# A change to a kernel

A Trainium2 kernel in raw Bass. Each change is traced through the code before it is run; then its result is given, and at the end why.

## The inputs

From the reference program:

~~~python
kernel_name = 'mk_early_fusion_embed_d1_tok_img512_r4_985651'
~~~

The reference program's inputs, by name, type and shape:

~~~text
x: float32 [4, 512, 64, 2]
x_txt: int32 [4, 77]
mask_BS_f1_0: float32 [4, 77]
L0_tok_w1: float32 [64, 8]
L0_tok_w2: float32 [64, 8]
L0_tok_w3: float32 [64, 64]
L0_tok_w4: float32 [64, 8]
L0_tok_w5: float32 [64, 8]
L0_tok_w6: float32 [64, 64]
L0_tok_w7: float32 [64, 8]
L0_tok_w8: float32 [64, 8]
L0_tok_w9: float32 [64, 64]
L0_tok_w10: float32 [64, 8]
L0_tok_w11: float32 [64, 8]
L0_tok_w12: float32 [64, 64]
L0_tok_alpha: float32 [1]
L0_tok_gamma: float32 [1]
L0_txt_item_emb: float32 [100001, 128]
L0_txt_pos_emb: float32 [200, 128]
L0_txt_Wq: float32 [4, 128, 128]
L0_txt_bq: float32 [4, 128]
L0_txt_Wk: float32 [4, 128, 128]
L0_txt_bk: float32 [4, 128]
L0_txt_Wv: float32 [4, 128, 128]
L0_txt_bv: float32 [4, 128]
L0_txt_Wo: float32 [4, 128, 128]
L0_txt_bo: float32 [4, 128]
L0_txt_ln1_g: float32 [4, 128]
L0_txt_ln1_b: float32 [4, 128]
L0_txt_ln2_g: float32 [4, 128]
L0_txt_ln2_b: float32 [4, 128]
L0_txt_W1: float32 [4, 128, 512]
L0_txt_b1: float32 [4, 512]
L0_txt_W2: float32 [4, 512, 128]
L0_txt_b2: float32 [4, 128]
L0_txt_lnf_g: float32 [128]
L0_txt_lnf_b: float32 [128]
L0_attn_W_q: float32 [128, 128]
L0_attn_W_k: float32 [128, 128]
L0_attn_W_v: float32 [512, 128]
L0_attn_W_out: float32 [128, 512]
L0_ffn_ln_g: float32 [128]
L0_ffn_ln_b: float32 [128]
L0_ffn_Wq: float32 [128, 128]
L0_ffn_Wk: float32 [128, 128]
L0_ffn_Wv: float32 [128, 128]
L0_ffn_Wo: float32 [128, 128]
L0_ffn_qn_g: float32 [64]
L0_ffn_kn_g: float32 [64]
L0_ffn_gate_W: float32 [128, 8]
L0_ffn_gate_b: float32 [8]
L0_ffn_W1: float32 [8, 128, 512]
L0_ffn_b1: float32 [8, 512]
L0_ffn_W2: float32 [8, 512, 128]
L0_ffn_b2: float32 [8, 128]
~~~

## The kernel

This version passes the check below. Parts that the changes do not touch are left out, as marked.

~~~python
from contextlib import ExitStack
import concourse.bass as bass
from concourse import mybir
F32 = mybir.dt.float32
F32R = mybir.dt.float32r
BF16 = mybir.dt.bfloat16
I32 = mybir.dt.int32
U32 = mybir.dt.uint32
ALU = mybir.AluOpType
ACT = mybir.ActivationFunctionType
AX = mybir.AxisListType
P = 128
BATCH, TOK, CH = 4, 512, 64
TXT = 77
D = 2 * CH
TT = TOK // P
TILES = TT + 1
T = TOK + TXT
ROWS = [P] * TT + [TXT]
# ... lines 20 to 24 left out
KT = FF // P
LH, LD, LV = 8, 16, 64
LVA = LV + 1
FH, FD = 2, 64
E, EF = 8, 512
EK = EF // P
PAIRS = BATCH // 2
POS = BATCH * T
TILES_ALL = BATCH * TILES
TXT_ROWS = [min(P, BATCH * TXT - r) for r in range(0, BATCH * TXT, P)]
GT = BATCH * TT + len(TXT_ROWS)
# ... lines 36 to 43 left out
def fusion_kernel(nc, A, out):
    ctx = ExitStack()
    with ctx:
        def sb(name, shape, dt=F32):
            return ctx.enter_context(nc.sbuf_tensor(name, shape, dt))
        def sem(name):
            return ctx.enter_context(nc.semaphore(name))
# ... lines 51 to 57 stand in the diff
            for n, c in names:
                VEC[n] = at
                at += c
            NVEC.append(at)
        seq = sb("seq", [P, BATCH * TILES, D])
        ident = sb("ident", [P, P])
# ... lines 64 to 70 left out
        vrow_f = sb("vrow_f", [NVEC[1], D])
        vcol_f = sb("vcol_f", [P, NVEC[1]])
# ... lines 73 to 90 left out
        w_lT = sb("w_lT", [P, 6 * P])
        w_loT = sb("w_loT", [P, 4, D])
        ones = sb("ones", [P, T])
        causal01 = sb("causal01", [P, P])
        w_fqkv = sb("w_fqkv", [P, 3 * D])
# ... lines 96 to 110 stand in the diff
            return first_half.enter_context(nc.sbuf_tensor(name, shape, dt))
        x_in = sb1("x_in", [P, TT, D])
        w_qk_in = sb1("w_qk_in", [P, 2, 4, DQ])
        w_qk = sb1("w_qk", [P, 2, 4, 32])
        low_sel = sb1("low_sel", [P, 2, 4])
        low_rows = sb1("low_rows", [P, 2])
        q_high = sb1("q_high", [P, TOK], F32R)
        k_high = sb1("k_high", [P, TOK], F32R)
        w_tv = sb1("w_tv", [P, 4 * CH])
        xT = sb1("xT", [P, TOK])
        qT = sb1("qT", [P, TOK], F32R)
        kT = sb1("kT", [P, TOK], F32R)
        v_tok = sb1("v_tok", [P, TT, 4 * CH])
        prob = sb1("prob", [P, 2, TOK])
        probT = sb1("probT", [P, 2, TOK])
# ... lines 126 to 164 left out
        first_half.close()
# ... lines 166 to 168 left out
        linear_part = ExitStack()
        def sb2(name, shape, dt=F32):
            return linear_part.enter_context(nc.sbuf_tensor(name, shape, dt))
# ... lines 172 to 178 left out
        lden = sb2("lden", [P, 2, TILES, LH])
        lrexp = sb2("lrexp", [P, 2, TILES, LH, LD])
        lqbd = sb2("lqbd", [P, 2, LH, P])
        la = sb2("la", [P, 2, LH, P])
# ... lines 183 to 192 stand in the diff
        CHUNKS = [(0, 3), (3, TILES)]
        BANK_LQ, BANK_LTXT, BANK_LK, BANK_LV = 0, 1, 2, 3
        COL_LK, COL_LQ = P, 2 * P
        TILE_ORDER = [3, 4, 2, 1, 0]
        FU = 2 * FH * TILES
        qkv = sb3("qkv", [P, 2, TILES, 3 * D])
        sq = sb3("sq", [P, 2, TILES, 2 * D])
        ss = sb3("ss", [P, 2, TILES, 2 * FH])
        ssr = sb3("ssr", [P, 2, TILES, 2 * FH])
# ... lines 202 to 209 left out
        foT = sb3("foT", [P, 2, T])
        attention_part.close()
        hid = sb("hid", [P, 4, TOK])
        hid_h = sb("hid_h", [P, 2, EK, TOK], F32R)
# ... lines 214 to 221 stand in the diff
            return psf[0:rows_, first * 512:first * 512 + width]
        S = {}
        for n in ("""const_pool x_loaded qk_weights qk_repeated qk_high params txt_ids txt_embed params_later setup_psum setup_done
                  proj_full xT_ready q_ready k_ready va_ready vb_ready
# ... lines 226 to 229 left out
                  tx_f1 tx_g tx_f2 seq_tok
                  block_params l_weights e_loaded e_high e_split l_wT l_wT_done
                  stat_tok rstd_lin stat_h rstd_h
                  la_norm la_normT la_hT la_qk la_min la_exp la_feat la_vfull la_vdone la_qz la_den la_rden la_rT la_q
# ... lines 234 to 242 stand in the diff
        AT_VALUES = [6, 7, 8, 9]
        AT_CTX_TURN, AT_OUT, AT_NORM2, AT_TURN2, AT_UP, AT_DOWN = 10, 11, 12, 15, 16, 17
        AT_SPLIT = 13
        HALF = HEADS * TXT // 2
# ... lines 247 to 252 left out
        block = ctx.enter_context(nc.Block())
        def nth(turn, per_turn, k):
            return turn * per_turn + k
        def add_bias(pool, rows_, l):
            pool.tensor_tensor(tx_res[:, :, :], tx[:, :, :],
                               rows_[:, bass.ds(l, 1), :].broadcast_to([TXT, BATCH, D]), ALU.add).then_inc(S["tx_resid"], 1)
        @block.sync
        def _(sp):
# ... lines 261 to 263 left out
            sp.dma_start(x_in[:, :, :], A["x"][0].rearrange("(t p) c s -> p t (c s)", p=P)).then_inc(S["x_loaded"], 16)
            sp.dma_start(tok_idx[:, :], A["x_txt"].rearrange("b s -> s b"), allow_slow_non_contiguous=True).then_inc(S["txt_ids"], 16)
            sp.wait_ge(S["const_pool"], 1)
            for name, chan, a in tokw:
                sp.dma_start(w_qk_in[chan:D:2, 0, a, :], A[f"L0_tok_{name}"]).then_inc(S["qk_weights"], 16)
            for name, chan, a in tokk:
                sp.dma_start(w_qk_in[chan:D:2, 1, a, :], A[f"L0_tok_{name}"]).then_inc(S["qk_weights"], 16)
            for name, chan, a in tokv:
                sp.dma_start(w_tv[chan:D:2, CH * a:CH * (a + 1)], A[f"L0_tok_{name}"]).then_inc(S["qk_weights"], 16)
            def param(dst, src):
                sp.dma_start(dst, src).then_inc(S["params"], 16)
            param(mix[:, 0:1], A["L0_tok_alpha"].partition_broadcast(P))
            param(mix[:, 1:2], A["L0_tok_gamma"].partition_broadcast(P))
            for n, src in (("bq", "txt_bq"), ("bk", "txt_bk"), ("g1", "txt_ln1_g"), ("c1", "txt_ln1_b"),
                           ("g2", "txt_ln2_g"), ("c2", "txt_ln2_b")):
                param(vrow[VEC[n]:VEC[n] + LAYERS, :], A[f"L0_{src}"])
            param(vrow[VEC["b1"]:VEC["b1"] + LAYERS * KT, :], A["L0_txt_b1"].rearrange("l (j p) -> (l j) p", p=P))
            param(pos[:, :], A["L0_txt_pos_emb"][0:TXT, :])
            param(padrow[:, :, :], A["mask_BS_f1_0"].partition_broadcast(TXT))
            def later(dst, src):
                sp.dma_start(dst, src).then_inc(S["params_later"], 16)
            later(bv_r[:, :, :], A["L0_txt_bv"].partition_broadcast(TXT))
            later(bo_r[:, :, :], A["L0_txt_bo"].partition_broadcast(TXT))
            later(b2_r[:, :, :], A["L0_txt_b2"].partition_broadcast(TXT))
            later(lnf_g[:, :], A["L0_txt_lnf_g"].partition_broadcast(TXT))
            later(lnf_b[:, :], A["L0_txt_lnf_b"].partition_broadcast(TXT))
            def layer_weights(l, first=False):
                for dst, src, loaded, used, per in (
# ... lines 292 to 297 left out
                    if not first:
                        sp.wait_ge(S[used], l * per)
                    t = A[f"L0_txt_{src}"]
# ... lines 301 to 303 left out
                    sp.dma_start(dst, s).then_inc(S[loaded], 16)
            layer_weights(0, first=True)
            def expert_weights(t):
                for k in range(2):
                    sp.dma_start(w1_raw[:, k, :], A["L0_ffn_W1"][2 * t + k, :, :]).then_inc(S["e_loaded"], 16)
            expert_weights(0)
            with sp.Fori(1, BATCH) as b:
                sp.wait_ge(S["proj_full"], nth(b, 5, -4))
                sp.dma_start(x_in[:, :, :], A["x"][b, :, :, :].rearrange("(t p) c s -> p t (c s)", p=P)).then_inc(S["x_loaded"], 16)
                layer_weights(b)
                sp.wait_ge(S["e_split"], b)
                expert_weights(b)
            def load(signal, dst, src):
                sp.dma_start(dst, src).then_inc(S[signal], 16)
# ... lines 318 to 323 stand in the diff
            for k, n in enumerate(("q", "k")):
                load("l_weights", w_lraw[:, k, :], A[f"L0_attn_W_{n}"])
            load("l_weights", w_lraw[:, 2:6, :], A["L0_attn_W_v"].rearrange("(j p) n -> p j n", p=P))
            load("l_weights", w_loraw[:, :], A["L0_attn_W_out"])
            for k, n in enumerate(("q", "k", "v")):
                load("block_params", w_fqkv[:, k * D:(k + 1) * D], A[f"L0_ffn_W{n}"])
            for e in range(E):
                load("block_params", w2_e[:, e * EK:(e + 1) * EK, :], A["L0_ffn_W2"][e].rearrange("(j p) n -> p j n", p=P))
# ... lines 332 to 345 stand in the diff
            sp.wait_ge(S["stored"], 16 * (BATCH + len(TXT_PIECES)))
        @block.gpsimd
        def _(pool):
            pool.memset(w_qk_in[:, :, :, :], 0.0)
            pool.memset(w_tv[:, :], 0.0)
            pool.memset(ident[:, :], 0.0)
            pool.drain().then_inc(S["const_pool"], 1)
            pool.affine_select(out=ident[:, :], in_=ident[:, :], compare_op=ALU.not_equal, fill=1.0,
# ... lines 354 to 357 left out
            for k, low in enumerate((2 * DQ, DQ)):
# ... lines 359 to 361 left out
            for k, low in enumerate((2 * DQ, DQ)):
# ... lines 363 to 374 left out
            for b in range(BATCH):
                pool.indirect_dma_start(
                    out=tx[:, b, :], out_offset=None, in_=A["L0_txt_item_emb"],
                    in_offset=bass.IndirectOffsetOnAxis(ap=tok_idx[:, b:b + 1].bitcast(U32), axis=0),
# ... lines 379 to 397 left out
            def rstd_txt(turn, k):
                pool.wait_ge(S["tx_stat"], nth(turn, 2, k))
                pool.tensor_tensor(tx_ve[:, :], tx_mv[:, :, 1], eps[0:TXT, 0:BATCH], ALU.add)
                pool.drain()
                pool.tensor_tensor(tx_rs[:, :], tx_ve[:, :], neghalf[0:TXT, 0:BATCH], ALU.pow).then_inc(S["tx_rstd"], 1)
            def deviations(tiles, n):
                pool.tensor_tensor(va_l[:, tiles], mv_l[:, tiles, 1], eps[:, 0:n], ALU.add)
                pool.tensor_tensor(nb_l[:, tiles], mv_l[:, tiles, 0], minus[:, 0:n], ALU.mult)
# ... lines 406 to 408 left out
                pool.tensor_tensor(nb_l[:, tiles], nb_l[:, tiles], rs_l[:, tiles], ALU.mult).then_inc(S["rstd_lin"], 1)
# ... lines 410 to 412 left out
            with pool.Fori(0, LAYERS) as l:
# ... lines 414 to 417 left out
                experts = bass.ds(2 * l, 2)
                pool.tensor_tensor(w1_l[:, experts, :], w1_raw[:, :, :], w1_h[:, experts, :].bitcast(F32), ALU.subtract).then_inc(S["e_split"], 1)
                pool.wait_ge(S["stat_tok"], nth(l, 1, 1))
                tiles = bass.ds(l * TILES, TT)
# ... lines 422 to 425 left out
            with pool.Fori(0, PAIRS) as p:
                for i in range(TILES):
                    for s in range(2):
# ... lines 429 to 433 left out
                        pool.tensor_tensor(lqbd[:, s, :, 0:r], lq[:, s, i * P:i * P + r].unsqueeze(1).broadcast_to([P, LH, r]),
                                           hmask[:, :].unsqueeze(2).broadcast_to([P, LH, r]), ALU.mult).then_inc(S["la_qbd"], 1)
                pool.wait_ge(S["stat_h"], nth(p, 1, 1))
                tiles = bass.ds(p * 2 * TILES, 2 * TILES)
                pool.tensor_tensor(va_f[:, tiles], mv_f[:, tiles, 1], eps[:, 0:2 * TILES], ALU.add)
# ... lines 439 to 441 left out
                pool.tensor_tensor(vb_f[:, tiles], rs_f[:, tiles], rs_f[:, tiles], ALU.mult)
                pool.drain()
                pool.tensor_tensor(vb_f[:, tiles], vb_f[:, tiles], mv_f[:, tiles, 1], ALU.mult)
                pool.drain()
                pool.tensor_tensor(vb_f[:, tiles], vb_f[:, tiles], eps[:, 0:2 * TILES], ALU.add)
                pool.drain()
                pool.tensor_tensor(va_f[:, tiles], vb_f[:, tiles], neghalf[:, 0:2 * TILES], ALU.pow)
                pool.drain()
                pool.tensor_tensor(rs_f[:, tiles], rs_f[:, tiles], va_f[:, tiles], ALU.mult)
# ... lines 451 to 457 stand in the diff
                        pool.wait_ge(S["fa_ss"], nth(p, 2 * TILES, 2 * (t1 - 1) + s + 1))
                        pool.tensor_tensor(ss[:, s, t0:t1, :], ss[:, s, t0:t1, :], tiny[:, 0:4 * (t1 - t0)].rearrange("p (t h) -> p t h", h=4), ALU.add)
                        pool.drain()
                        pool.tensor_tensor(ssr[:, s, t0:t1, :], ss[:, s, t0:t1, :], neghalf[:, 0:4 * (t1 - t0)].rearrange("p (t h) -> p t h", h=4), ALU.pow).then_inc(S["fa_rs"], 1)
                half = bass.ds(p * (E * EK // 2), E * EK // 2)
                pool.tensor_copy(w2_h[:, half, :], w2_e[:, half, :])
                pool.drain()
                pool.tensor_tensor(w2_l[:, half, :], w2_e[:, half, :], w2_h[:, half, :].bitcast(F32), ALU.subtract).then_inc(S["w2_split"], 1)
                for s in range(2):
                    pool.wait_ge(S["y_high"], nth(p, 2, s + 1))
                    for cols in (bass.ds((2 * p + s) * TOK, TOK), bass.ds(BATCH * TOK + (2 * p + s) * TXT, TXT)):
                        op = pool.tensor_tensor(y_l[:, cols], y_all[:, cols], y_h[:, cols].bitcast(F32), ALU.subtract)
                    op.then_inc(S["y_split"], 1)
        @block.tensor
        def _(pe):
            def transpose(dst, src, rows_in):
                return pe.transpose(dst, src, ident[0:rows_in, 0:rows_in])
# ... lines 475 to 479 left out
            def tok_project_qk(b):
                pe.wait_ge(S["xT_ready"], nth(b, 1, 1))
                for k, bank in enumerate((BANK_Q, BANK_K)):
# ... lines 483 to 629 left out
            pe.wait_ge(S["params"], 16 * N_PARAMS)
            transpose(ps[:, 7, 0:NVEC[0]], vrow[:, :], NVEC[0]).then_inc(S["setup_psum"], 1)
            pe.wait_ge(S["setup_done"], 1)
            with pe.Fori(0, BATCH - 1) as t:
# ... lines 634 to 640 stand in the diff
                transpose(ps[:, 2, k * P:(k + 1) * P], w_loraw[:, k * P:(k + 1) * P], P)
            transpose(ps[:, 3, 0:NVEC[1]], vrow_f[:, :], NVEC[1]).then_inc(S["l_wT"], 1)
            pe.wait_ge(S["l_wT_done"], 1)
            pe.wait_ge(S["tx_norm"], 2 * LAYERS + 1)
            def wide(bank, lhsT, rhs, width=T):
                pe.matmul(banks(bank, 512), lhsT, rhs[:, 0:512], start=True, stop=True)
                return pe.matmul(ps[:, bank + 1, 0:width - 512], lhsT, rhs[:, 512:width], start=True, stop=True)
# ... lines 648 to 687 left out
            with pe.Fori(0, PAIRS) as p:
# ... lines 689 to 693 left out
                for s in range(2):
                    pe.wait_ge(S["la_hT"], nth(p, 4, s + 1))
                    for w, bank in ((w_key, BANK_LK), (w_query, BANK_LQ)):
                        pe.matmul(ps[:, 4 * s + bank, :], w, sT[:, s, 0:TOK], start=True, stop=True).then_inc(S["la_qk"], 1)
                for i in range(TILES):
# ... lines 699 to 706 left out
                    if i == 3:
                        for s in range(2):
                            pe.wait_ge(S["la_hT"], nth(p, 4, s + 3))
                            for w, col in ((w_key, COL_LK), (w_query, COL_LQ)):
                                pe.matmul(ps[:, 4 * s + BANK_LTXT, col:col + TXT], w, sT[:, s, TOK:T], start=True, stop=True).then_inc(S["la_qk"], 1)
# ... lines 712 to 738 left out
                        la_outputs(p, s, i)
                    if i < TT:
                        for s in range(2):
                            la_state(p, s, i)
# ... lines 743 to 749 stand in the diff
                r, width = ROWS[i], min((i + 1) * P, T)
                if n >= 2:
                    pe.wait_ge(S["fa_exp"], nth(p, FU, n - 1))
                lhsT = fq[h * FD:(h + 1) * FD, s, i * P:i * P + r]
                for c, w in ((0, min(width, 512)), (512, width - 512)):
# ... lines 755 to 785 left out
            with pe.Fori(0, PAIRS) as p:
# ... lines 787 to 798 left out
                for g, (t0, t1) in enumerate(CHUNKS):
                    for s in range(2):
                        pe.wait_ge(S["fa_norm"], nth(p, 4, 2 * g + s + 1))
                        for part in range(2):
                            for i in range(t0, t1):
                                r = ROWS[i]
                                c0 = (4 * s + 2 * part) * 512 + i * P
                                mm = transpose(psf[:, c0:c0 + r], qkv[0:r, s, i, part * D:(part + 1) * D], r)
# ... lines 807 to 820 left out
            pe.wait_ge(S["y_done"], BATCH + 2)
            pe.wait_ge(S["e_split"], BATCH)
            for j, r in enumerate([P] * (BATCH * TT) + TXT_ROWS):
                mm = pe.matmul(ps[0:r, 7, j * E:(j + 1) * E], y_all[:, j * P:j * P + r], w_gate[:, :], start=True, stop=True)
# ... lines 825 to 830 stand in the diff
                    for f in range(EK):
                        n = e * EK + f
                        if n >= 4:
                            pe.wait_ge(S["up_done"], nth(c, E * EK, n - 3))
# ... lines 835 to 846 stand in the diff
                        for k, (w, h) in enumerate(((w2_h, hid_h), (w2_l, hid_h), (w2_h, hid_l))):
                            mm = pe.matmul(ps[:, 4 + (e + 1) % 2, 0:width], w[:, e * EK + f, :], h[:, e % 2, f, 0:width],
# ... lines 849 to 880 stand in the diff
                experts(c, [P] * TT, bass.ds(c * TOK, TOK))
            experts(BATCH, TXT_ROWS, slice(BATCH * TOK, POS))
            turn_back(BATCH, TXT_ROWS)
        @block.vector
        def _(dve):
            def one(buffer, k):
                return buffer[:, bass.ds(k, 1), :].rearrange("p a d -> p (a d)")
            def seq_at(k):
                return one(seq, k)
# ... lines 890 to 892 left out
            dve.memset(seq[:, :, :], 0.0)
            def tok_queries_keys(b):
                for k, (dst, high, bank, ready) in enumerate(((qT, q_high, BANK_Q, "q_ready"), (kT, k_high, BANK_K, "k_ready"))):
                    dve.wait_ge(S["qk_high"], nth(b, 2, k + 1))
                    dve.scalar_tensor_tensor(dst[:, :], high[:, :].bitcast(F32), low_rows[:, k:k + 1], ps[:, bank, :],
                                             ALU.mult, ALU.add).then_inc(S[ready], 1)
# ... lines 899 to 904 left out
            def tok_out(b, n):
# ... lines 906 to 909 left out
                if a % 2 == 0:
                    dve.tensor_scalar(intra[:, s, :], o, rsum[:, n:n + 1], mix[:, s:s + 1], ALU.mult, ALU.mult).then_inc(S["out_done"], 1)
                else:
                    dst = seq[:, bass.ds(b * TILES + i, 1), s * CH:(s + 1) * CH]
                    dve.scalar_tensor_tensor(dst, o.unsqueeze(1), rsum[:, n:n + 1], intra[:, s, :].unsqueeze(1), ALU.mult, ALU.add).then_inc(S["out_done"], 1)
# ... lines 915 to 921 left out
            def normalise(l, k):
                dve.wait_ge(S["tx_rstd"], nth(l, 2, k))
                for b in range(BATCH):
                    mm = dve.tensor_scalar(tx_n[:, b, :], tx[:, b, :], tx_mv[:, b, 0:1], tx_rs[:, b:b + 1], ALU.subtract, ALU.mult)
                mm.then_inc(S["tx_norm"], 1)
            def scale_turned(l, k, g, c):
                dve.wait_ge(S["tx_normT"], nth(l, 2, k))
                dve.tensor_scalar(hT[:, :], ps[:, BANK_TX, 0:SEQ4], vcol[:, bass.ds(VEC[g] + l, 1)], vcol[:, bass.ds(VEC[c] + l, 1)],
                                  ALU.mult, ALU.add).then_inc(S["tx_hT"], 1)
            def txt_kbd(l, b):
                dve.scalar_tensor_tensor(
                    kbd[:, b, :].rearrange("p (h t) -> p h t", h=HEADS),
                    ps[:, BANK_TK, b * TXT:(b + 1) * TXT].unsqueeze(1).broadcast_to([P, HEADS, TXT]),
                    vcol[:, bass.ds(VEC["bk"] + l, 1)],
                    hmask[:, :].unsqueeze(2).broadcast_to([P, HEADS, TXT]), ALU.add, ALU.mult).then_inc(S["tx_kbd"], 1)
# ... lines 937 to 943 left out
            def txt_shift(l, b):
# ... lines 945 to 948 left out
                dve.tensor_tensor(ts[:, b, :].rearrange("p (g h t) -> p g h t", g=2, h=HEADS // 2), scores,
                                  tnm[:, b, :].rearrange("p (g h) -> p g h", g=2).unsqueeze(3).broadcast_to([TXT, 2, HEADS // 2, TXT]),
                                  ALU.add).then_inc(S["tx_shift"], 1)
            def txt_context(l, b):
# ... lines 953 to 956 left out
                dve.tensor_tensor(tctx[:, b, :].rearrange("p (h d) -> p h d", h=HEADS), o[:, :, 0:HD],
                                  trs[:, b, :].unsqueeze(2).broadcast_to([TXT, HEADS, HD]), ALU.mult).then_inc(S["tx_ctx"], 1)
# ... lines 959 to 965 left out
            def first_loop_turn(t, last=False):
                for n in range(UNITS + 2):
# ... lines 968 to 992 left out
                    if n == AT_SPLIT:
                        dve.wait_ge(S["e_loaded"], nth(t, 32, 32))
                        dve.tensor_copy(w1_h[:, bass.ds(2 * t, 2), :], w1_raw[:, :, :]).then_inc(S["e_high"], 1)
# ... lines 996 to 1009 left out
                dve.tensor_copy(mv_l[:, bass.ds(t * TILES, TT), :], mv5[:, 0:TT, :]).then_inc(S["stat_tok"], 1)
# ... lines 1011 to 1049 left out
            def la_features(p, s, text):
# ... lines 1051 to 1056 left out
                for k, part in enumerate((lt1, lt2)):
                    dve.wait_ge(S["la_qk"], nth(p, 8, k0 + (2 if text else k + 1)))
                    dve.tensor_scalar(part[:, s, cols], src[k], 0.0, None, ALU.min).then_inc(S["la_min"], 1)
                for k, (part, feat) in enumerate(((lt1, lk), (lt2, lq))):
                    dve.wait_ge(S["la_exp"], nth(p, 8, k0 + k + 1))
                    dve.scalar_tensor_tensor(feat[:, s, cols], src[k], 0.0, part[:, s, cols], ALU.max, ALU.add).then_inc(S["la_feat"], 1)
            def la_running(p):
                dve.drain()
                for s in range(2):
                    dve.tensor_tensor_scan(lz[:, s, 0:T], ones[:, :], lk[:, s, :], 0.0, ALU.mult, ALU.add)
                dve.drain()
                for s in range(2):
                    dve.tensor_tensor(lz[:, s, 0:T], lz[:, s, 0:T], lq[:, s, :], ALU.mult).then_inc(S["la_qz"], 1)
            def la_reciprocal(p, s):
# ... lines 1071 to 1076 left out
                dve.tensor_copy(lrexp[:, s, :, :, :], den.unsqueeze(3).broadcast_to([P, TILES, LH, LD])).then_inc(S["la_rden"], 1)
            def la_mask(p, s, i):
# ... lines 1079 to 1081 left out
                dve.tensor_tensor(la[0:r, s, :, 0:r].rearrange("p (g h) t -> p g h t", g=2),
                                  ps[0:r, bank:bank + 2, 0:4 * r].rearrange("p g (h t) -> p g h t", h=4),
                                  causal01[0:r, 0:r].unsqueeze(1).unsqueeze(1).broadcast_to([r, 2, 4, r]),
                                  ALU.mult).then_inc(S["la_masked"], 1)
            def la_keep_state(p, s, i):
                dve.wait_ge(S["la_state"], nth(p, 2 * TT, 2 * i + s + 1))
                dve.tensor_tensor(lsbd[:, s, :].rearrange("p (h v) -> p h v", h=LH), ps[:, 4 * s + 1, :].rearrange("p (h v) -> p h v", h=LH),
                                  hmask[:, :].unsqueeze(2).broadcast_to([P, LH, LV]), ALU.mult).then_inc(S["la_sbd"], 1)
            def la_residual(p, s, i):
                r = ROWS[i]
                dve.wait_ge(S["la_y"], nth(p, 2 * TILES, 2 * i + s + 1))
                at_ = seq[0:r, bass.ds((2 * p + s) * TILES + i, 1), :]
                dve.tensor_tensor(at_, ps[0:r, 4 * s, 0:D].unsqueeze(1), at_, ALU.add).then_inc(S["seq_tile"], 1)
            with dve.Fori(0, PAIRS) as p:
# ... lines 1096 to 1101 left out
                for s in range(2):
                    dve.wait_ge(S["la_rT"], nth(p, 2, s + 1))
                    dve.tensor_tensor(lq[:, s, :], banks(4 * s + 2, T), lq[:, s, :], ALU.mult).then_inc(S["la_q"], 1)
# ... lines 1105 to 1121 left out
                    dve.bn_stats(st5[:, s, TT, :], seq_at((2 * p + s) * TILES + TT))
                dve.drain()
                for s in range(2):
                    for i in range(TILES):
# ... lines 1126 to 1132 stand in the diff
            dve.drain()
            units = [(i, h, s) for i in TILE_ORDER for h in range(FH) for s in range(2)]
            def rowmax(p, n):
                i, h, s = units[n]
                r, width = ROWS[i], min((i + 1) * P, T)
                dve.wait_ge(S["fa_s"], nth(p, FU, n + 1))
                dve.tensor_reduce(fnm[0:r, n:n + 1], banks(4 * s, width, r), AX.X, ALU.max, negate=True).then_inc(S["fa_max"], 1)
            def scale(p, n):
                i, h, s = units[n]
                r, width = ROWS[i], min((i + 1) * P, T)
# ... lines 1143 to 1147 left out
                dve.tensor_scalar(fpn[0:r, s, 0:width], fp[0:r, s, 0:width], frs[0:r, n:n + 1], None, ALU.mult).then_inc(S["fa_pn"], 1)
# ... lines 1149 to 1159 left out
            with dve.Fori(0, PAIRS) as p:
                for s in range(2):
                    dve.wait_ge(S["fa_xT"], nth(p, 2, s + 1))
                    dve.tensor_scalar(sT[:, s, 0:T], banks(4 * s, T), vcol_f[:, VEC["fg"]:VEC["fg"] + 1],
                                      vcol_f[:, VEC["fc"]:VEC["fc"] + 1], ALU.mult, ALU.add).then_inc(S["fa_hT"], 1)
                def lengths(i):
                    for s in range(2):
                        dve.wait_ge(S["fa_qkv_sb"], nth(p, 2 * TILES, 2 * i + s + 1))
                        dve.tensor_tensor(sq[:, s, i, :], qkv[:, s, i, 0:2 * D], qkv[:, s, i, 0:2 * D], ALU.mult)
                    dve.drain()
                    for s in range(2):
                        dve.tensor_reduce(ss[:, s, i, :], sq[:, s, i, :].rearrange("p (h d) -> p h d", d=FD), AX.X, ALU.add).then_inc(S["fa_ss"], 1)
                for i in range(TILES):
                    lengths(i)
                for g, (t0, t1) in enumerate(CHUNKS):
                    for s in range(2):
                        dve.wait_ge(S["fa_rs"], nth(p, 4, 2 * g + s + 1))
                        qk4 = qkv[:, s, t0:t1, 0:2 * D].rearrange("p t (h d) -> p t h d", d=FD)
                        dve.tensor_tensor(qk4, qk4, ssr[:, s, t0:t1, :].unsqueeze(3).broadcast_to([P, t1 - t0, 2 * FH, FD]), ALU.mult).then_inc(S["fa_norm"], 1)
                for s in range(2):
                    dve.wait_ge(S["fa_T"], nth(p, 4, 2 * s + 1))
                    dve.tensor_scalar(fq[:, s, :], banks(4 * s, T), qkg[:, 0:1], None, ALU.mult).then_inc(S["fa_qT"], 1)
# ... lines 1182 to 1188 left out
                for s in range(2):
                    dve.wait_ge(S["y_done"], nth(p, 2, s + 3))
                    for cols in (bass.ds((2 * p + s) * TOK, TOK), bass.ds(BATCH * TOK + (2 * p + s) * TXT, TXT)):
                        op = dve.tensor_copy(y_h[:, cols], y_all[:, cols])
                    op.then_inc(S["y_high"], 1)
            dve.memset(lg[:, :, :], 0.0)
            dve.wait_ge(S["g_ps"], 1)
            dve.drain()
            for rows_, t0, t1 in ((P, 0, GT - 1), (TXT_ROWS[-1], GT - 1, GT)):
                dve.tensor_tensor(lg[0:rows_, t0:t1, :], ps[0:rows_, 7, t0 * E:t1 * E].rearrange("p (t e) -> p t e", e=E),
                                  gb_r[0:rows_, :].unsqueeze(1).broadcast_to([rows_, t1 - t0, E]), ALU.add)
            dve.drain()
            dve.tensor_reduce(lgm[:, :], lg[:, :, :], AX.X, ALU.max, negate=True)
            dve.drain()
            dve.tensor_tensor(lg[:, :, :], lg[:, :, :], lgm[:, :].unsqueeze(2).broadcast_to([P, GT, E]), ALU.add).then_inc(S["g_shift"], 1)
            dve.wait_ge(S["g_exp"], 1)
            dve.tensor_reduce(lgm[:, :], lg[:, :, :], AX.X, ALU.add)
# ... lines 1206 to 1224 stand in the diff
            def experts(c, rows, first=False):
                width = sum(rows)
# ... lines 1227 to 1264 stand in the diff
            experts(0, [P] * TT, first=True)
            with dve.Fori(1, BATCH) as c:
                experts(c, [P] * TT)
            dve.wait_ge(S["txt_moved"], 16 * len(TXT_PIECES))
            experts(BATCH, TXT_ROWS)
            finish(BATCH, TXT_ROWS, lambda i, r: txt_acc[0:r, i:i + 1, :])
        @block.scalar
        def _(act):
            def tok_exp(b, n):
# ... lines 1274 to 1276 left out
                act.activation(prob[:, n % 2, :], ps[:, n % 2, :], ACT.Exp, bias=nmax[:, n:n + 1],
# ... lines 1278 to 1287 left out
            def txt_gelu(l):
                for j in range(KT):
                    act.wait_ge(S["tx_f1"], nth(l, KT, j + 1))
                    act.activation(gact[:, j, :], ps[:, BANKS_UP[j], 0:SEQ4], ACT.Gelu,
                                   bias=vcol[:, bass.ds(VEC["b1"] + l * KT + j, 1)]).then_inc(S["tx_g"], 1)
# ... lines 1293 to 1295 left out
            def tok_high(b):
                for k, (high, bank) in enumerate(((q_high, BANK_Q), (k_high, BANK_K))):
                    act.wait_ge(S["proj_full"], nth(b, 5, k + 2))
                    act.activation(high[:, :], ps[:, bank, :], ACT.Copy).then_inc(S["qk_high"], 1)
            def first_loop_turn(t, last=False):
# ... lines 1301 to 1304 left out
                for n in range(UNITS + 2):
                    if n < UNITS:
                        tok_exp(t, n)
                    if n == AT_PROJECT:
                        act.wait_ge(S["tx_q"], nth(t, 1, 1))
                        act.activation(tqT[:, :], ps[:, BANK_TQ, 0:SEQ4], ACT.Identity, bias=bq4[:, bass.ds(t, 1)], scale=HD ** -0.5).then_inc(S["tx_qs"], 1)
# ... lines 1311 to 1338 left out
            def normalise5(p, s, tiles, rs, nb, done):
                for i in tiles:
                    k = (2 * p + s) * TILES + i
                    op = act.activation(xn[:, s, i, :], seq[:, bass.ds(k, 1), :].rearrange("p a d -> p (a d)"), ACT.Identity,
                                        bias=nb[:, bass.ds(k, 1)], scale=rs[:, bass.ds(k, 1)])
                op.then_inc(S[done], 1)
            with act.Fori(0, PAIRS) as p:
# ... lines 1346 to 1348 left out
                for s in range(2):
                    act.wait_ge(S["la_normT"], nth(p, 4, s + 1))
                    act.activation(sT[:, s, 0:TOK], ps[:, 4 * s, :], ACT.Copy).then_inc(S["la_hT"], 1)
                def exps(s, text):
                    cols = slice(TOK, T) if text else slice(0, TOK)
                    for k, part in enumerate((lt1, lt2)):
                        act.wait_ge(S["la_min"], nth(p, 8, 4 * text + 2 * s + k + 1))
                        act.activation(part[:, s, cols], part[:, s, cols], ACT.Exp).then_inc(S["la_exp"], 1)
# ... lines 1357 to 1367 left out
                for s in range(2):
                    act.wait_ge(S["la_normT"], nth(p, 4, s + 3))
                    act.activation(sT[:, s, TOK:T], ps[:, 4 * s + BANK_LTXT, 0:TXT], ACT.Copy).then_inc(S["la_hT"], 1)
# ... lines 1371 to 1384 left out
            units = [(i, h, s) for i in TILE_ORDER for h in range(FH) for s in range(2)]
            def exp(p, n):
                i, h, s = units[n]
                r, width = ROWS[i], min((i + 1) * P, T)
# ... lines 1389 to 1391 left out
                act.activation(fp[0:r, s, 0:width], banks(4 * s, width, r), ACT.Exp, bias=fnm[0:r, n:n + 1],
# ... lines 1393 to 1404 left out
            def copy_oT(p, n):
                i, h, s = units[n]
                if h == FH - 1:
# ... lines 1408 to 1410 left out
            with act.Fori(0, PAIRS) as p:
# ... lines 1412 to 1428 left out
                for s in range(2):
                    act.wait_ge(S["y_ps"], nth(p, 2, s + 1))
                    act.activation(y_all[:, bass.ds((2 * p + s) * TOK, TOK)], ps[:, 4 * s, :], ACT.Copy)
                    act.activation(y_all[:, bass.ds(BATCH * TOK + (2 * p + s) * TXT, TXT)], ps[:, 4 * s + 1, 0:TXT], ACT.Copy).then_inc(S["y_done"], 1)
            act.wait_ge(S["g_shift"], 1)
            act.activation(lg[:, :, :], lg[:, :, :], ACT.Exp).then_inc(S["g_exp"], 1)
            def experts(c, width):
                for n in range(E * EK):
                    e, f = divmod(n, EK)
                    act.wait_ge(S["up"], nth(c, E * EK, n + 1))
                    if n >= 4:
                        act.wait_ge(S["hid_split"], nth(c, E * EK, n - 3))
# ... lines 1441 to 1448 stand in the diff
N_PARAMS = 2 + 6 + 1 + 1 + 1
def kernel(**inputs):
    import numpy as np
    import concourse.bacc as bacc
# ... lines 1453 to 1455 left out
    for name, value in inputs.items():
        a = np.ascontiguousarray(value)
        arrays["in_" + name] = a
        aps[name] = nc.dram_tensor("in_" + name, a.shape, mybir.dt.from_np(a.dtype), kind="ExternalInput").ap()
    out = nc.dram_tensor("out", (BATCH, T, D), F32, kind="ExternalOutput").ap()
# ... lines 1461 to 1463 left out
~~~

## The check

Each version is built for the chip and then run in the instruction-level simulator with its race detector on. The run must end, and the outputs must be finite and agree with the reference within bounds. A version can fail by a data race, a semaphore race, a deadlock, NaN or inf, wrong values, a read of memory that it has not written, or a refusal by the build. The simulator fills memory that was never written with NaN and refuses most reads of bytes that still belong to an earlier tile. The race detector takes semaphore waits and drains, with what follows from them, as order. Queue order serves between TensorE's matmuls and transposes, except in the row-tile case below; on another engine it does not order a compute instruction's write after an earlier compute instruction's read, whatever the distance. It also counts as data races, when nothing orders them, two engines on one PSUM bank and 32-partition quadrant, reads included; two matmuls from different row tiles of one tiling mode into one bank and quadrant; and two Pool instructions in which different Q7 cores both read or both write the same 16 partitions, the cores being counted from each operand's start partition. A wait on an engine's compute instruction covers its earlier compute instructions. Most reads of SBUF or PSUM bytes last written under another tensor's name are refused, padding included.

## Change 1, to the kernel above

~~~diff
--- before.py
+++ after.py
@@ -51,7 +51,7 @@
         TP = TILES * P
         vec_txt = [("bq", LAYERS), ("bk", LAYERS), ("g1", LAYERS), ("c1", LAYERS), ("g2", LAYERS),
                    ("c2", LAYERS), ("b1", LAYERS * KT)]
-        vec_last = [("eb", E * EK), ("fg", 1), ("fc", 1), ("qn", 1), ("kn", 1)]
+        vec_last = [("eb", E * EK), ("b2", E), ("fg", 1), ("fc", 1), ("qn", 1), ("kn", 1)]
         VEC, NVEC = {}, []
         for names in (vec_txt, vec_last):
             at = 0
@@ -96,15 +96,19 @@
         w_fo = sb("w_fo", [P, D])
         w_gate = sb("w_gate", [P, E])
         gb_r = sb("gb_r", [P, E])
-        b2_e = sb("b2_e", [2 * E, D])
         identb = sb("identb", [P, P], BF16)
         causalb = sb("causalb", [P, P], BF16)
         w1_h = sb("w1_h", [P, E, EF], F32R)
         w1_l = sb("w1_l", [P, E, EF], F32R)
-        w2_e = sb("w2_e", [P, E * EK, D])
+        w2_raw = ExitStack()
+        w2_e = w2_raw.enter_context(nc.sbuf_tensor("w2_e", [P, E * EK, D], F32))
+        w2_raw.close()
+        gate_b = sb("gate_b", [P, E, TOK])
         lg = sb("lg", [P, GT, E])
         lgm = sb("lgm", [P, GT])
-        gate = sb("gate", [P, GT, E])
+        gate_img = sb("gate_img", [P, E, BATCH * TT])
+        gate_txt = sb("gate_txt", [P, E, len(TXT_ROWS)])
+        gate_row = sb("gate_row", [P, 2, P])
         txt_acc = sb("txt_acc", [P, len(TXT_ROWS), D])
         first_half = ExitStack()
         def sb1(name, shape, dt=F32):
@@ -183,10 +187,8 @@
         lo = sb2("lo", [P, 2, 4, P])
         lsbd = sb2("lsbd", [P, 2, LH * LV])
         linear_part.close()
-        gate_parts = sb("gate_parts", [P, GT, 2, E], F32R)
         w2_h = sb("w2_h", [P, E * EK, D], F32R)
         w2_l = sb("w2_l", [P, E * EK, D], F32R)
-        gate_sel = sb("gate_sel", [2 * E, E, P], F32R)
         attention_part = ExitStack()
         def sb3(name, shape, dt=F32):
             return attention_part.enter_context(nc.sbuf_tensor(name, shape, dt))
@@ -214,8 +216,10 @@
         hid_l = sb("hid_l", [P, 2, EK, TOK], F32R)
         gated = sb("gated", [P, 2, TOK])
         acc = sb("acc", [P, TOK])
-        gateT = sb("gateT", [2 * E, TOK], F32R)
-        gate_c = sb("gate_c", [P, 4, 2 * E])
+        gimg_d = nc.dram_tensor("gimg_d", (E * BATCH * TT, P), F32).ap()
+        gtxt_d = nc.dram_tensor("gtxt_d", (E * len(TXT_ROWS), P), F32).ap()
+        gimg_rows = gimg_d.rearrange("(e t) p -> e (t p)", e=E)
+        gtxt_rows = gtxt_d.rearrange("(e t) p -> e (t p)", e=E)
         ps = ctx.enter_context(nc.psum_tensor("ps", [P, 8, 512], F32))
         psf = ps[:, :, :].rearrange("p b n -> p (b n)")
         def banks(first, width, rows_=P):
@@ -234,9 +238,10 @@
                   la_ktps la_ktok la_qbd la_at la_masked la_ot la_lo la_state la_sbd la_y seq_tile lin_free
                   fa_xn fa_xT fa_hT fa_qkv fa_qkv_sb fa_ss fa_rs fa_norm fa_T fa_qT fa_kT fa_s fa_max fa_exp fa_pn
                   fa_pt fa_pT_act fa_pT_dve fa_o fa_oT y_ps y_done y_high y_split
-                  g_ps g_shift g_exp g_chunk g_tps g_T b2_ps acc_init txt_moved w2_split
-                  up up_done hid_split gate_ps down acc_used acc_done y_turned chunk_done stored""").split():
+                  g_ps g_shift g_exp g_ready g_turned g_row g_kept txt_moved w2_split
+                  up up_done hid_split down acc_used acc_done y_turned chunk_done stored""").split():
             S[n] = sem(n)
+        gate_in = [sem(f"gate_in{e}") for e in range(E)]
         AT_NORM1, AT_TURN1, AT_PROJECT = 1, 2, 3
         AT_SCORES = [4, 5, 6, 7]
         AT_TURN = [5, 6, 7, 8]
@@ -318,6 +323,7 @@
             load("l_weights", vrow_f[VEC["eb"]:VEC["eb"] + E * EK, :], A["L0_ffn_b1"].rearrange("e (j p) -> (e j) p", p=P))
             load("l_weights", vrow_f[VEC["fg"]:VEC["fg"] + 1, :], A["L0_ffn_ln_g"].unsqueeze(0))
             load("l_weights", vrow_f[VEC["fc"]:VEC["fc"] + 1, :], A["L0_ffn_ln_b"].unsqueeze(0))
+            load("l_weights", vrow_f[VEC["b2"]:VEC["b2"] + E, :], A["L0_ffn_b2"])
             for h in range(FH):
                 load("l_weights", vrow_f[VEC["qn"]:VEC["qn"] + 1, h * FD:(h + 1) * FD], A["L0_ffn_qn_g"].unsqueeze(0))
                 load("l_weights", vrow_f[VEC["kn"]:VEC["kn"] + 1, h * FD:(h + 1) * FD], A["L0_ffn_kn_g"].unsqueeze(0))
@@ -332,14 +338,30 @@
             load("block_params", w_fo[:, :], A["L0_ffn_Wo"])
             load("block_params", w_gate[:, :], A["L0_ffn_gate_W"])
             load("block_params", gb_r[:, :], A["L0_ffn_gate_b"].partition_broadcast(P))
-            for k in range(2):
-                load("block_params", b2_e[k * E:(k + 1) * E, :], A["L0_ffn_b2"])
             sp.wait_ge(S["lin_free"], BATCH + 2)
             for b, r0, tile_, p0, n in TXT_PIECES:
                 sp.dma_start(txt_acc[p0:p0 + n, tile_, :], seq[r0:r0 + n, b * TILES + TT, :]).then_inc(S["txt_moved"], 16)
-            for b in range(BATCH):
-                sp.wait_ge(S["chunk_done"], b + 1)
-                sp.dma_start(out[b, 0:TOK, :].rearrange("(t p) c -> p t c", p=P), seq[:, TILES * b:TILES * b + TT, :]).then_inc(S["stored"], 16)
+            sp.wait_ge(S["g_row"], 1)
+            sp.dma_start(gimg_d, gate_row[:, 0, :]).then_inc(S["g_kept"], 16)
+            sp.dma_start(gtxt_d, gate_row[0:E * len(TXT_ROWS), 1, :]).then_inc(S["g_kept"], 16)
+            sp.wait_ge(S["g_kept"], 32)
+            sp.wait_ge(S["w2_split"], PAIRS)
+            def spread_gates(c, first=False):
+                for e in range(E):
+                    if not first:
+                        sp.wait_ge(S["acc_used"], nth(c, E, e + 1 - E))
+                    sp.dma_start(gate_b[:, e, :], gimg_rows[e:e + 1, bass.ds(c * TOK, TOK)].partition_broadcast(P)).then_inc(gate_in[e], 16)
+            def store_chunk(b):
+                sp.wait_ge(S["chunk_done"], nth(b, 1, 1))
+                sp.dma_start(out[bass.ds(b, 1), 0:TOK, :].rearrange("a (t p) c -> p (a t) c", p=P), seq[:, bass.ds(b * TILES, TT), :]).then_inc(S["stored"], 16)
+            spread_gates(0, first=True)
+            for c in range(1, BATCH):
+                spread_gates(c)
+                store_chunk(c - 1)
+            for e in range(E):
+                sp.wait_ge(S["acc_used"], nth(BATCH, E, e + 1 - E))
+                sp.dma_start(gate_b[:, e, 0:BATCH * TXT], gtxt_rows[e:e + 1, 0:BATCH * TXT].partition_broadcast(P)).then_inc(gate_in[e], 16)
+            store_chunk(BATCH - 1)
             sp.wait_ge(S["chunk_done"], BATCH + 1)
             for b, r0, tile_, p0, n in TXT_PIECES:
                 sp.dma_start(out[b, TOK + r0:TOK + r0 + n, :], txt_acc[p0:p0 + n, tile_, :]).then_inc(S["stored"], 16)
@@ -451,7 +473,7 @@
                 pool.tensor_tensor(nb_f[:, tiles], mv_f[:, tiles, 0], minus[:, 0:2 * TILES], ALU.mult)
                 pool.drain()
                 pool.tensor_tensor(nb_f[:, tiles], nb_f[:, tiles], rs_f[:, tiles], ALU.mult).then_inc(S["rstd_h"], 1)
-            pool.wait_ge(S["block_params"], 16 * (8 + E))
+            pool.wait_ge(S["block_params"], 16 * (6 + E))
             with pool.Fori(0, PAIRS) as p:
                 for g, (t0, t1) in enumerate(CHUNKS):
                     for s in range(2):
@@ -634,7 +656,7 @@
                 first_loop_turn(t)
             first_loop_turn(BATCH - 1, last=True)
             pe.wait_ge(S["seq_tok"], BATCH)
-            pe.wait_ge(S["l_weights"], 16 * (4 + 3 + 2 * FH))
+            pe.wait_ge(S["l_weights"], 16 * (4 + 4 + 2 * FH))
             for k in range(6):
                 mm = transpose(ps[:, k // 4, k % 4 * P:(k % 4 + 1) * P], w_lraw[:, k, :], P)
             for k in range(4):
@@ -743,7 +765,7 @@
                 for s in range(2):
                     la_project(p, s, TT)
             pe.wait_ge(S["lin_free"], BATCH + 2)
-            pe.wait_ge(S["block_params"], 16 * (8 + E))
+            pe.wait_ge(S["block_params"], 16 * (6 + E))
             units = [(i, h, s) for i in TILE_ORDER for h in range(FH) for s in range(2)]
             def fa_scores(p, n):
                 i, h, s = units[n]
@@ -825,6 +847,10 @@
             mm.then_inc(S["g_ps"], 1)
             pe.wait_ge(S["y_split"], BATCH)
             pe.wait_ge(S["w2_split"], PAIRS)
+            def turn_gates():
+                pe.wait_ge(S["g_ready"], 1)
+                transpose(ps[:, 6, 0:P], gate_img[:, :, :].rearrange("p e t -> p (e t)"), P)
+                transpose(ps[0:E * len(TXT_ROWS), 6, P:2 * P], gate_txt[:, :, :].rearrange("p e t -> p (e t)"), P).then_inc(S["g_turned"], 1)
             def experts(c, rows, cols, first=False):
                 width = sum(rows)
                 def up(e):
@@ -835,12 +861,8 @@
                         for k, (w, y) in enumerate(((w1_h, y_h), (w1_h, y_l), (w1_l, y_h))):
                             mm = pe.matmul(ps[:, n % 4, 0:width], w[:, e, f * P:(f + 1) * P], y[:, cols], start=(k == 0), stop=(k == 2))
                         mm.then_inc(S["up"], 1)
-                def gates(e):
-                    if e >= 2:
-                        pe.wait_ge(S["acc_used"], nth(c, E, e - 1))
-                    pe.matmul(ps[:, 6 + e % 2, 0:width], gate_sel[:, e, :], gateT[:, 0:width], start=True, stop=True).then_inc(S["gate_ps"], 1)
                 def down(e):
-                    if e >= 2:
+                    if e >= 2 or not first:
                         pe.wait_ge(S["acc_used"], nth(c, E, e - 1))
                     for f in range(EK):
                         pe.wait_ge(S["hid_split"], nth(c, E * EK, e * EK + f + 1))
@@ -849,32 +871,18 @@
                                            start=(f == 0 and k == 0), stop=(f == EK - 1 and k == 2))
                     mm.then_inc(S["down"], 1)
                 up(0)
-                pe.wait_ge(S["g_chunk"], nth(c, 1, 1))
-                if not first:
-                    pe.wait_ge(S["acc_used"], nth(c, E, 0))
-                for i, r in enumerate(rows):
-                    mm = transpose(ps[0:2 * E, 6, i * P:i * P + r], gate_c[0:r, i, :], r)
-                mm.then_inc(S["g_tps"], 1)
-                if not first:
+                if first:
+                    turn_gates()
+                else:
                     turn_back(c - 1, [P] * TT)
-                up(1)
-                pe.wait_ge(S["g_T"], nth(c, 1, 1))
-                pe.matmul(ps[:, 4, 0:width], b2_e[:, :], gateT[:, 0:width].bitcast(F32), start=True, stop=True).then_inc(S["b2_ps"], 1)
-                if not first:
-                    pe.wait_ge(S["chunk_done"], c)
-                gates(0)
-                down(0)
-                for e in range(1, E):
+                for e in range(E):
                     if e < E - 1:
                         up(e + 1)
-                    if e == 1:
-                        pe.wait_ge(S["acc_init"], nth(c, 1, 1))
-                    gates(e)
                     down(e)
             def turn_back(c, rows):
                 pe.wait_ge(S["acc_done"], nth(c, 1, 1))
                 for i, r in enumerate(rows):
-                    mm = transpose(ps[0:r, 5, i * P:(i + 1) * P], acc[:, i * P:i * P + r], P)
+                    mm = transpose(ps[0:r, 6, i * P:(i + 1) * P], acc[:, i * P:i * P + r], P)
                 mm.then_inc(S["y_turned"], 1)
             experts(0, [P] * TT, slice(0, TOK), first=True)
             with pe.Fori(1, BATCH) as c:
@@ -1126,7 +1134,7 @@
                         dve.bn_aggr(mv5[:, s * TILES + i, :], st5[:, s, i, :])
                 dve.drain()
                 dve.tensor_copy(mv_f[:, bass.ds(p * 2 * TILES, 2 * TILES), :], mv5[:, :, :]).then_inc(S["stat_h"], 1)
-            dve.wait_ge(S["block_params"], 16 * (8 + E))
+            dve.wait_ge(S["block_params"], 16 * (6 + E))
             dve.wait_ge(S["l_wT_done"], 1)
             dve.scalar_tensor_tensor(qkg[:, :], vcol_f[:, VEC["qn"]:VEC["qn"] + 1], FD ** 0.5,
                                      vcol_f[:, VEC["kn"]:VEC["kn"] + 1], ALU.mult, ALU.mult)
@@ -1206,19 +1214,20 @@
             dve.drain()
             dve.reciprocal(lgm[:, :], lgm[:, :])
             dve.drain()
-            dve.tensor_tensor(gate[:, :, :], lg[:, :, :], lgm[:, :].unsqueeze(2).broadcast_to([P, GT, E]), ALU.mult)
-            dve.drain()
-            dve.tensor_copy(gate_parts[:, :, 0, :], gate[:, :, :])
-            dve.tensor_tensor(gate_sel[:, :, :], ident[0:2 * E, 0:E].unsqueeze(2).broadcast_to([2 * E, E, P]),
-                              ident[0:2 * E, E:2 * E].unsqueeze(2).broadcast_to([2 * E, E, P]), ALU.add)
-            dve.drain()
-            dve.tensor_tensor(gate_parts[:, :, 1, :], gate[:, :, :], gate_parts[:, :, 0, :].bitcast(F32), ALU.subtract)
-            dve.drain()
+            for part, t0, t1 in ((gate_img, 0, BATCH * TT), (gate_txt, BATCH * TT, GT)):
+                op = dve.tensor_tensor(part[:, :, :].rearrange("p e t -> p t e"), lg[:, t0:t1, :],
+                                       lgm[:, t0:t1].unsqueeze(2).broadcast_to([P, t1 - t0, E]), ALU.mult)
+            op.then_inc(S["g_ready"], 1)
+            def keep_gate_rows():
+                dve.wait_ge(S["g_turned"], 1)
+                dve.tensor_copy(gate_row[:, 0, :], ps[:, 6, 0:P])
+                dve.tensor_copy(gate_row[0:E * len(TXT_ROWS), 1, :], ps[0:E * len(TXT_ROWS), 6, P:2 * P])
+                dve.drain().then_inc(S["g_row"], 1)
             def finish(c, rows, tile_at):
                 dve.wait_ge(S["y_turned"], nth(c, 1, 1))
                 for i, r in enumerate(rows):
                     at_ = tile_at(i, r)
-                    op = dve.tensor_tensor(at_, ps[0:r, 5, i * P:(i + 1) * P].unsqueeze(1), at_, ALU.add)
+                    op = dve.tensor_tensor(at_, ps[0:r, 6, i * P:(i + 1) * P].unsqueeze(1), at_, ALU.add)
                 op.then_inc(S["chunk_done"], 1)
             def signal_tile(c):
                 return lambda i, r: seq[0:r, bass.ds(c * TILES + i, 1), :]
@@ -1227,38 +1236,40 @@
                 def low(e, f):
                     n = e * EK + f
                     dve.wait_ge(S["up_done"], nth(c, E * EK, n + 1))
+                    if f == EK - 1:
+                        if e >= 2 or not first:
+                            dve.wait_ge(S["down"], nth(c, E, e - 1))
+                        dve.tensor_copy(hid_h[:, e % 2, f, 0:width], hid[:, n % 4, 0:width])
+                        dve.drain()
                     dve.tensor_tensor(hid_l[:, e % 2, f, 0:width], hid[:, n % 4, 0:width],
                                       hid_h[:, e % 2, f, 0:width].bitcast(F32), ALU.subtract).then_inc(S["hid_split"], 1)
                 def gated_product(e):
-                    dve.wait_ge(S["gate_ps"], nth(c, E, e + 1))
-                    dve.tensor_copy(gated[:, e % 2, 0:width], ps[:, 6 + e % 2, 0:width])
-                    dve.drain()
+                    dve.wait_ge(gate_in[e], nth(c, 16, 16))
                     dve.wait_ge(S["down"], nth(c, E, e + 1))
-                    dve.tensor_tensor(gated[:, e % 2, 0:width], ps[:, 4 + (e + 1) % 2, 0:width], gated[:, e % 2, 0:width], ALU.mult).then_inc(S["acc_used"], 1)
+                    dst = acc[:, 0:width] if e == 0 else gated[:, e % 2, 0:width]
+                    dve.scalar_tensor_tensor(dst, ps[:, 4 + (e + 1) % 2, 0:width], vcol_f[:, VEC["b2"] + e:VEC["b2"] + e + 1],
+                                             gate_b[:, e, 0:width], ALU.add, ALU.mult).then_inc(S["acc_used"], 1)
                 def accumulate(e):
                     op = dve.tensor_tensor(acc[:, 0:width], gated[:, e % 2, 0:width], acc[:, 0:width], ALU.add)
                     if e == E - 1:
                         op.then_inc(S["acc_done"], 1)
-                dve.tensor_copy(gate_c[:, 0:len(rows), :], gate_parts[:, bass.ds(c * TT, len(rows)), :, :].bitcast(F32)
-                                .rearrange("p t k e -> p t (k e)")).then_inc(S["g_chunk"], 1)
                 low(0, 0)
                 low(0, 1)
-                dve.wait_ge(S["g_tps"], nth(c, 1, 1))
-                dve.tensor_copy(gateT[:, 0:width], ps[0:2 * E, 6, 0:width]).then_inc(S["g_T"], 1)
+                if first:
+                    keep_gate_rows()
                 low(0, 2)
                 low(0, 3)
                 if not first:
                     finish(c - 1, [P] * TT, signal_tile(c - 1))
                 for f in range(EK):
                     low(1, f)
-                dve.wait_ge(S["b2_ps"], nth(c, 1, 1))
-                dve.tensor_copy(acc[:, 0:width], ps[:, 4, 0:width]).then_inc(S["acc_init"], 1)
                 for e in range(E):
                     gated_product(e)
                     if e + 2 < E:
                         low(e + 2, 0)
-                    dve.drain()
-                    accumulate(e)
+                    if e >= 1:
+                        dve.drain()
+                        accumulate(e)
                     if e + 2 < E:
                         for f in range(1, EK):
                             low(e + 2, f)
@@ -1441,8 +1452,10 @@
                     if f == 0 and e >= 2:
                         act.wait_ge(S["down"], nth(c, E, e - 1))
                     bias = vcol_f[:, VEC["eb"] + n:VEC["eb"] + n + 1]
-                    act.activation(hid[:, n % 4, 0:width], ps[:, n % 4, 0:width], ACT.Gelu_apprx_tanh, bias=bias)
-                    act.activation(hid_h[:, e % 2, f, 0:width], ps[:, n % 4, 0:width], ACT.Gelu_apprx_tanh, bias=bias).then_inc(S["up_done"], 1)
+                    op = act.activation(hid[:, n % 4, 0:width], ps[:, n % 4, 0:width], ACT.Gelu_apprx_tanh, bias=bias)
+                    if f < EK - 1:
+                        op = act.activation(hid_h[:, e % 2, f, 0:width], ps[:, n % 4, 0:width], ACT.Gelu_apprx_tanh, bias=bias)
+                    op.then_inc(S["up_done"], 1)
             with act.Fori(0, BATCH) as c:
                 experts(c, TOK)
             experts(BATCH, BATCH * TXT)
~~~

### Trace

1. Hunks in order.
 - `vec_last` gains `("b2", E)`: NVEC[1] goes from 36 to 44, so `vrow_f` and `vcol_f` grow.
 - `b2_e` and `gate` go. `w2_e` is entered and closed at once, then `gate_b` [P,8,512] is allocated. `gate_img`, `gate_txt` and `gate_row` are new.
 - `gate_parts`, `gate_sel`, `gateT` and `gate_c` go. DRAM scratch `gimg_d`, `gtxt_d` comes.
 - Semaphores: six out, `g_ready g_turned g_row g_kept` and eight `gate_in` in.
 - SP: `b2` load, gate spill, gate spread, stores interleaved.
 - `block_params` becomes 6+E, `l_weights` 4+4+2·FH.
 - PE: `turn_gates`, no gate or b2 matmuls; `turn_back` moves from bank 5 to bank 6.
 - DVE: gate parts, `keep_gate_rows`, `low` writes `hid_h` for f = 3, fused `gated_product`.
 - ACT: no second Gelu for f = 3.

2. Counts. `l_weights`: q, k, v, out are 4; eb, fg, fc, b2 are 4; qn and kn in two halves are 4: 12, as waited. `block_params`: 3 + 8 + 3 = 14 = 6+E, in Pool, PE and DVE. `vrow_f` rows 32+8+1+1+1+1 = 44 are all loaded, and the transpose takes `NVEC[1]`. The copy into `vcol_f` is left out. Closed as far as printed.

3. Space. The base loses 512 + 608 and gains 512 + 96 + 1024 + 32, +544 bytes. The later part loses 1216 + 4096 + 2048 + 256. `w2_e` and `gate_b` are both 16384 bytes per partition. The total cannot be formed and growth is small.

4. Does `gate_b` over `w2_e` clobber or read stale bytes? Pool reads `w2_e` for the last time in the subtract that increments `w2_split`; `sp.wait_ge(S["w2_split"], PAIRS)` stands before `spread_gates`. Each `gate_b[:, e, 0:width]` is DMA-written before its reader waits `gate_in[e]`; text reads 308 columns and the DMA writes 308. Using a tensor after its stack closes already happens with `x_in`. Closed.

5. Moved neighbours: `w2_h` now takes the place of `gate_parts` in the allocation order, over linear-part bytes. Pool writes it after `fa_ss` of that turn, which descends from PE work behind `lin_free >= BATCH + 2`. Attention tensors also follow that wait; `hid` and its neighbours follow `y_split`. The exact old neighbours are left out, but those waits come after the linear part.

6. Gate layout. `gate_img` viewed `p t e` is [128,16,8], matching `lg[:, 0:16, :]`; `gate_txt` takes tiles 16 to 18. Rows 52 and up of the last tile come from the zero memset of `lg`, so they are finite. The transposes give partition e·16+t in `ps[:, 6, 0:128]` and e·3+t in `ps[0:24, 6, 128:256]`. `gimg_rows[e, c*512 ...]` is then tiles 4c to 4c+3, and `gtxt_rows` has 384 columns with 308 used. Values agree.

7. Spill order. `g_ready` rides on the second DVE write and covers the first. `g_turned` rides on the second transpose; PE completes in order. DVE copies both pieces, drains, and increments `g_row`. SP waits it, issues two DMAs, and waits `g_kept` 32, the full count of both. The DMA page of the Trainium skill makes the full increment the sign that data has landed, so the later DRAM reads are ordered.

8. DMA operands. `gimg_rows[e:e+1, ...]` is [1,512], and `partition_broadcast(P)` prepends a dimension elsewhere (`bv_r[:, :, :]` from a layered bias). Could [P,1,512] against `gate_b[:, e, :]` [P,512] be refused? Element counts and order agree, and the extra dimension is of size 1. No printed line settles whether unit dimensions are compared; the Trainium skill does not say. A residual risk, not a finding.

9. `gate_in` turns. DVE waits 16c+16. SP reuses slot e at `acc_used >= 8c+e-7`, exactly chunk c-1, expert e: c = 1, e = 0 gives 1; c = 3, e = 7 gives 24; text e = 0 gives 25. The DVE read of `gate_b` is the instruction that increments. One DMA per `gate_in[e]` is in flight, since `acc_used` follows the wait. No semaphore race.

10. SP cycle? `store_chunk(0)` waits `chunk_done` 1, met in DVE `experts(1)` before its gated products; gates for chunk 1 were issued earlier. `store_chunk(2)` needs 3, met in chunk 3, whose gates precede it. Text gates precede `store_chunk(3)`, whose 4 is met in the text chunk before its products. No cycle.

11. PE and DVE, chunk 0. `up(0)`, then `turn_gates`; DVE does `low(0,0)`, `low(0,1)`, copies the gates, then `low(0,2)` and `low(0,3)`. `up(1)` needs `up_done` from 1; `down(0)` needs `hid_split` 1 to 4. `gated_product(0)` needs `down` 1, and `low(2,3)` needs `down` 1, already met. `up(2)` at n = 11 waits `up_done` 8, and ACT n = 7 waits `hid_split` 4. `down(2)` waits `acc_used` 1. It progresses.

12. Banks. `down(e)` uses bank 5 for even e and 4 for odd. Its wait 8c+e-1 is the read of e-2; c = 1 gives 7 for e = 0 (expert 6) and 8 for e = 1. Removal of `chunk_done` from PE is safe for bank 5 because `turn_back` is in 6. Bank 6: `keep_gate_rows` precedes `acc_done` 1 in DVE order, and `finish(c-2)` precedes the next `acc_done`; PE waits `acc_done` before writing. Bank 7 is no longer written after the logits. Up banks at n < 4 in a later chunk follow `down(7)`, whose `hid_split` descends from all `up_done`.

13. Can the new DVE write of `hid_h[:, e % 2, 3]` race with DVE's own read in `low(e-2, 3)` or PE's read? The wait `down >= 8c+e-1` means `down(e-2)` finished, and that matmul waited for the matching `hid_split`. For c = 1, e = 0 it is 7, e = 1 it is 8. First chunk, e < 2, has no earlier access. The copy is followed by a drain before the subtract, and `hid_split` covers both. ACT refills `hid` only after `hid_split` n-3. The source `hid` holds the same Gelu, rounded into F32R as `w1_h` is. Closed.

14. `acc` and `gated`. Product 0 writes `acc`; the drain before `accumulate(1)` orders it. `gated` slot e%2 is rewritten after `accumulate(e-2)`, with the drain of turn e-1 between: e = 7 follows `accumulate(5)` and the drain of turn 6. Across chunks, `acc_done` to `turn_back` to `y_turned` to `finish` stands before product 0, so neither DVE's nor PE's old accesses race. The final text chunk follows the same chain.

15. Operands: `scalar_tensor_tensor` has one PSUM tensor, an SBUF [P,1] scalar and an SBUF tensor, all from partition 0. The PSUM page of the Trainium skill allows one PSUM tensor input. The result (y + b2)·gate summed over experts equals the old sum with b2 included, with gates unsplit.

16. Weighing: no race, cycle, stale read or value error was traced. The riskiest new access is the `gate_b` DMA over `w2_e`, closed by `sp.wait_ge(S["w2_split"], PAIRS)`; the unit dimension of the broadcast and the small unseen space growth remain. The forecast is a pass.

Verdict before the run: it passes the check (chance of passing: 79 in 100).

### Result

The version passed the check. It also gave the right result on a Trainium2 chip.

## Why change 1 passed

A near version failed with a semaphore race:

~~~text
SemaphoreRace: DVE (I-4549) waits for semaphore $224 gate_in >= 16, which can be met by SP (I-179) (incremented it to 16) and also by SP (I-186) (incremented it to 128): on hardware the wait may pass after either.
~~~

From that version to this one:

~~~diff
--- before.py
+++ after.py
@@ -239,7 +239,8 @@
                   fa_xn fa_xT fa_hT fa_qkv fa_qkv_sb fa_ss fa_rs fa_norm fa_T fa_qT fa_kT fa_s fa_max fa_exp fa_pn
                   fa_pt fa_pT_act fa_pT_dve fa_o fa_oT y_ps y_done y_high y_split
-                  g_ps g_shift g_exp g_ready g_turned g_row g_kept gate_in txt_moved w2_split
+                  g_ps g_shift g_exp g_ready g_turned g_row g_kept txt_moved w2_split
                   up up_done hid_split down acc_used acc_done y_turned chunk_done stored""").split():
             S[n] = sem(n)
+        gate_in = [sem(f"gate_in{e}") for e in range(E)]
         AT_NORM1, AT_TURN1, AT_PROJECT = 1, 2, 3
         AT_SCORES = [4, 5, 6, 7]
@@ -350,5 +351,5 @@
                     if not first:
                         sp.wait_ge(S["acc_used"], nth(c, E, e + 1 - E))
-                    sp.dma_start(gate_b[:, e, :], gimg_rows[e:e + 1, bass.ds(c * TOK, TOK)].partition_broadcast(P)).then_inc(S["gate_in"], 16)
+                    sp.dma_start(gate_b[:, e, :], gimg_rows[e:e + 1, bass.ds(c * TOK, TOK)].partition_broadcast(P)).then_inc(gate_in[e], 16)
             def store_chunk(b):
                 sp.wait_ge(S["chunk_done"], nth(b, 1, 1))
@@ -360,5 +361,5 @@
             for e in range(E):
                 sp.wait_ge(S["acc_used"], nth(BATCH, E, e + 1 - E))
-                sp.dma_start(gate_b[:, e, 0:BATCH * TXT], gtxt_rows[e:e + 1, 0:BATCH * TXT].partition_broadcast(P)).then_inc(S["gate_in"], 16)
+                sp.dma_start(gate_b[:, e, 0:BATCH * TXT], gtxt_rows[e:e + 1, 0:BATCH * TXT].partition_broadcast(P)).then_inc(gate_in[e], 16)
             store_chunk(BATCH - 1)
             sp.wait_ge(S["chunk_done"], BATCH + 1)
@@ -1244,5 +1245,5 @@
                                       hid_h[:, e % 2, f, 0:width].bitcast(F32), ALU.subtract).then_inc(S["hid_split"], 1)
                 def gated_product(e):
-                    dve.wait_ge(S["gate_in"], nth(c, 16 * E, 16 * (e + 1)))
+                    dve.wait_ge(gate_in[e], nth(c, 16, 16))
                     dve.wait_ge(S["down"], nth(c, E, e + 1))
                     dst = acc[:, 0:width] if e == 0 else gated[:, e % 2, 0:width]
~~~

The fragile point is the signal that tells DVE a gate row has landed. In `spread_gates(0, first=True)` SP issues eight DMAs with no wait between them, each adding 16. The near version put all eight on one `gate_in`. Its message pairs DVE I-4549, waiting `gate_in >= 16`, with SP I-179 (to 16) and SP I-186 (to 128, which is 8·16): the wait could pass on another expert's increments. The deciding rule is in the message and in the DMA page of the Trainium skill: DMAs from one queue need not complete in order, so two in flight on one semaphore leave a partial count ambiguous.

The passing version holds through `gate_in = [sem(f"gate_in{e}") for e in range(E)]`, with `.then_inc(gate_in[e], 16)` on both the image and the text DMA and `dve.wait_ge(gate_in[e], nth(c, 16, 16))` at the reader.

Reuse is serial: SP waits `S["acc_used"]` at 8c+e-7, 1 for c = 1, e = 0 and 25 for the text at e = 0. That increment belongs to the DVE instruction that read the slot, after its own `gate_in[e]` wait. So one DMA per semaphore is in flight, and the same wait protects the overwrite of `gate_b[:, e, :]`.

The trace in hindsight. The forecast was right. Step 9 decided it: a semaphore per expert, one DMA in flight on each, and the slot freed by `acc_used`. It did not spell out that the eight first DMAs run together, the case the near version failed on. Step 8 left open whether [P,1,512] against [P,512] is accepted; the pass settles that the build takes it. Step 2 rested on the left-out copy into `vcol_f`, step 3 on a space total that could not be formed, and step 5 on unseen neighbours; the pass closes these for this version.

To carry over. When a change issues several DMAs without waits between them and a consumer waits for each one, check that each in-flight DMA has its own semaphore, and that the next DMA on it waits for a signal that follows the consumer's earlier wait or the increments which that wait counted.
